# A change to a kernel

A Trainium2 kernel in Tile. Each change is traced through the code before it is run; then its result is given, and at the end why.

## The inputs

From the reference program:

~~~python
kernel_name = 'mk_vit_tower_d2_tok_img256_9cb0e7'
~~~

The reference program's inputs, by name, type and shape:

~~~text
x: float32 [4, 3, 224, 224]
L0_tok_ln1_g: float32 [192]
L0_tok_ln1_b: float32 [192]
L0_tok_W1: float32 [192, 256]
L0_tok_b1: float32 [256]
L0_tok_ln2_g: float32 [256]
L0_tok_ln2_b: float32 [256]
L0_tok_Wp1: float32 [256, 256]
L0_tok_bp1: float32 [256]
L0_tok_lnp_g: float32 [256]
L0_tok_lnp_b: float32 [256]
L0_tok_Wp2: float32 [256, 256]
L0_tok_bp2: float32 [256]
L0_attn_gamma: float32 [256]
L0_attn_beta: float32 [256]
L0_attn_Wq: float32 [256, 256]
L0_attn_Wk: float32 [256, 256]
L0_attn_Wv: float32 [256, 256]
L0_attn_Wg: float32 [256, 256]
L0_attn_bg: float32 [256]
L0_attn_Wo: float32 [256, 256]
L0_attn_bo: float32 [256]
L0_ffn_router_w1: float32 [256, 128]
L0_ffn_router_b1: float32 [128]
L0_ffn_router_w2: float32 [128, 6]
L0_ffn_router_b2: float32 [6]
L0_ffn_expert_w1: float32 [6, 256, 256]
L0_ffn_expert_b1: float32 [6, 256]
L0_ffn_expert_w2: float32 [6, 256, 256]
L0_ffn_expert_b2: float32 [6, 256]
L0_ffn_expert_w3: float32 [6, 256, 256]
L0_ffn_expert_b3: float32 [6, 256]
L1_attn_W_qkv: float32 [256, 768]
L1_attn_b_qkv: float32 [768]
L1_attn_W_out: float32 [256, 256]
L1_attn_b_out: float32 [256]
L1_ffn_sW1: float32 [256, 256]
L1_ffn_sb1: float32 [256]
L1_ffn_sW2: float32 [256, 128]
L1_ffn_sb2: float32 [128]
L1_ffn_sW3: float32 [128, 256]
L1_ffn_sb3: float32 [256]
L1_ffn_eW1: float32 [4, 256, 128]
L1_ffn_eb1: float32 [4, 128]
L1_ffn_eW2: float32 [4, 128, 64]
L1_ffn_eb2: float32 [4, 64]
L1_ffn_eW3: float32 [4, 64, 256]
L1_ffn_eb3: float32 [4, 256]
L1_ffn_gW: float32 [256, 4]
L1_ffn_gb: float32 [4]
~~~

## The kernel

This version passes the check below. Parts that the changes do not touch are left out, as marked.

~~~python
import math
from contextlib import ExitStack
import concourse.bass as bass
import concourse.tile as tile
from concourse import mybir
from concourse.masks import make_identity
from concourse._compat import with_exitstack
F32 = mybir.dt.float32
I32 = mybir.dt.int32
AF = mybir.ActivationFunctionType
ALU = mybir.AluOpType
AX = mybir.AxisListType
P = 128
TT = 112
NI = 4
TPI = 7
NT = NI * TPI
SEQ = TPI * TT
TOK = NI * SEQ
REP = 3
D = 256
PATCH = 8
CH = 3
HP = 28
PD = CH * PATCH * PATCH
KP = PD // 2
GT = 4
GN = GT * TT
HALF = SEQ // 2
E0 = 6
# ... lines 31 to 36 stand in the diff
XROWS = DUMMY + BLK
EW = 6 * D + 4
HEADS = 8
CHEAD = D // HEADS
@with_exitstack
def tile_vit_tower(ctx: ExitStack, tc: tile.TileContext, a: dict, out: bass.AP):
    nc = tc.nc
    const = ctx.enter_context(tc.tile_pool(name="const", bufs=1))
# ... lines 45 to 51 stand in the diff
        return psum.tile([P, 512], F32, tag="ps", name=name)
    turn = [0]
    def copy_out(dst, src):
        turn[0] += 1
        if turn[0] % 2:
            nc.scalar.copy(dst, src)
        else:
            nc.vector.tensor_copy(dst, src)
    def bias_relu(dst, src, bias):
# ... lines 61 to 65 left out
    ident = const.tile([P, P], F32, tag="ident", name="ident")
# ... lines 67 to 71 left out
    ones = const.tile([P, 1], F32, tag="ones", name="ones")
# ... lines 73 to 85 left out
    before = const.tile([TT, TT], F32, tag="before", name="before")
# ... lines 87 to 93 left out
    NQ = QMAX * E0
# ... lines 95 to 102 left out
    blk = const.tile([NQ, NBLK], F32, tag="blk", name="blk")
    for i in range(NBLK):
        nc.vector.memset(blk[:, i : i + 1], float(i))
    shift = const.tile([1, 3, NBLK], F32, tag="shift", name="shift")
    nc.vector.memset(shift, 0.0)
    nc.vector.memset(shift[:, 0, :], float(DUMMY))
    tcol = const.tile([NQ, 4], F32, tag="tcol", name="tcol")
    pt = ps_tile("ptable")
# ... lines 111 to 113 left out
    rows = {}
    plan = []
    def want(key, src, n, width=P):
        rows[key] = sum(k for _, k, _ in plan)
# ... lines 118 to 134 left out
    for src, n, width in plan:
        nc.gpsimd.dma_start(out=stage[r0 : r0 + n, :width], in_=src)
        r0 += n
    cols = const.tile([P, nrows], F32, tag="cols", name="cols")
    def col(key, i=0, n=P):
        return cols[:n, rows[key] + i : rows[key] + i + 1]
    def col2(key):
        return cols[:, rows[key] : rows[key] + 2]
    def spread(pool, key, src, eng=nc.gpsimd):
        n = src.shape[0]
        t = pool.tile([TT, n], F32, tag=key, name=key)
        eng.dma_start(out=t, in_=src.partition_broadcast(TT))
        return t
    def weight(pool, key, src, p=P, eng=nc.sync):
        k, n = src.shape
        t = pool.tile([p, k // p, n], F32, tag=key, name=key)
# ... lines 151 to 160 stand in the diff
    tokp = tok.enter_context(tc.tile_pool(name="tok", bufs=1))
    WID = HP * PATCH
    CY = CH * PATCH
    img = tokp.tile([TT, 32, WID], F32, tag="img", name="img")
    for b in range(NI):
        eng = nc.scalar if b % 2 else nc.sync
        eng.dma_start(
            out=img[b * HP : (b + 1) * HP, :CY, :].rearrange("h (c p) w -> h c (p w)", c=CH),
# ... lines 169 to 176 left out
    dram = ctx.enter_context(tc.tile_pool(name="dram", bufs=1, space=bass.MemoryType.DRAM))
    xrows = dram.tile([XROWS, D], F32, tag="xrows", name="xrows")
    yrows = dram.tile([XROWS, D], F32, tag="yrows", name="yrows")
# ... lines 180 to 210 left out
    def ln_stats(src, n, twice=False):
# ... lines 212 to 227 left out
    def normalised(src, n, twice=False):
# ... lines 229 to 237 left out
            pt = ps_tile("pt")
# ... lines 239 to 243 left out
    def mm_t(n, w, wcols, xT, name, chunks=2):
        pm = ps_tile(name)
# ... lines 246 to 251 left out
    def mm_rows(tiles, xT, w, name, chunks=2):
        pm = ps_tile(name)[:TT].rearrange("p (t d) -> p t d", t=2)
# ... lines 254 to 261 left out
    def halves(tiles):
        return [tiles[i : i + 2] for i in range(0, len(tiles), 2)]
# ... lines 264 to 267 left out
    def turn_patches(k):
        for c in range(2):
            pt = ps_tile("ptp")
            for j in range(GT):
                for g in range(4):
                    nc.tensor.matmul(
                        pt[32 * g : 32 * (g + 1), j * TT : (j + 1) * TT],
                        img[:, :, (k * GT + j) * PATCH + 4 * c + g], ident[:TT, :TT],
                        start=True, stop=True,
                    )
            nc.scalar.copy(
                pT[:, c, :, k * GT : (k + 1) * GT],
# ... lines 280 to 294 stand in the diff
                W1g[:, i, :], W1[:, i, :], gbT[:, i, 0:1], None, ALU.mult
            )
        pw = ps_tile("pbw")[:TT, :D]
        for i in range(2):
            nc.tensor.matmul(pw, bb[:, i, :], W1[:, i, :], start=(i == 0), stop=(i == 1))
        pm = ps_tile("pw1m")[:KP, :D]
        for i in range(2):
            nc.tensor.matmul(
                pm, allones[:KP, :KP], W1g[:, i, :], start=(i == 0), stop=(i == 1)
            )
        nc.vector.tensor_tensor(b1, pw, b1, ALU.add)
        for i in range(2):
# ... lines 307 to 313 stand in the diff
                nc.tensor.matmul(
                    pp[:, i, :], perm[:, half, i].rearrange("p g k -> p (g k)"),
                    W1g[:, half, :], start=(half == 0), stop=(half == 1),
                )
# ... lines 318 to 346 stand in the diff
        nc.vector.tensor_reduce(div4, by4, AX.X, ALU.add)
        by_x = ident[:KP, :KP].rearrange("p (y x c) -> p x c y", x=PATCH, c=CH)
        for half in range(2):
            for i in range(2):
                nc.vector.tensor_copy(
                    perm[:, half, i, :, :CY].rearrange("p g (c y) -> p g c y", c=CH)[
# ... lines 353 to 356 left out
        for k in range(HP // GT):
            if k == 5:
                W1g = first_layer()
# ... lines 360 to 362 left out
        rtok = patch_scales(pst)
# ... lines 364 to 367 left out
    def added(pm_of, dst, bias, stats, scale=None):
# ... lines 369 to 372 left out
        for two in halves(range(GT)):
            pm = pm_of(two)
# ... lines 375 to 400 left out
    def turned_rows(xn, func, g, b):
        xT = tokw.tile([P, 2, GN], F32, tag=f"xT{g}", name=f"xT{g}")
        def put(c, pt):
            nc.scalar.activation(xT[:, c, :], pt, func, scale=col(g, c), bias=col(b, c))
        transposed(xn, GT, put)
        return xT
    second, third = {}, {}
    def tokenize(g):
        if 1 <= g <= len(groups):
            tT = turned_rows(second.pop(g - 1), AF.Identity, "ln2_g", "ln2_b")
        if g >= 2:
# ... lines 412 to 418 stand in the diff
            )
        if 1 <= g <= len(groups):
            y2 = tokw.tile([TT, GT, D], F32, tag="y2", name="y2", bufs=1)
            stats2 = added(
                lambda two: mm_rows(two, lambda c, j: tT[:, c, cut(j, 1)], Wp1, "pwp1"),
# ... lines 424 to 438 left out
    def top2(lg, n, E, w):
        def b(x):
            return x.unsqueeze(2).to_broadcast([TT, n, E])
        def t3(tag, e=E):
            return small.tile([TT, GT, e], F32, tag=f"{tag}{E}", name=tag)[:, :n, :]
        def t2(tag):
            return small.tile([TT, GT], F32, tag=tag, name=tag)[:, :n]
# ... lines 446 to 477 left out
    def centred_weights():
        qkw = Wqkv[:, :, : 2 * D].rearrange("p c (i d) -> p c i d", i=2)
        mean = w1p.tile([P, 2, 2], F32, tag="mean", name="mean")
        nc.vector.tensor_reduce(mean, qkw, AX.X, ALU.add)
        nc.vector.tensor_scalar(mean, mean, 1.0 / D, None, ALU.mult)
        nc.vector.tensor_tensor(
            qkw, qkw, mean.unsqueeze(3).to_broadcast([P, 2, 2, D]), ALU.subtract
        )
        qkb = bqkv[:, : 2 * D].rearrange("p (i d) -> p i d", i=2)
        meanb = w1p.tile([TT, 2], F32, tag="meanb", name="meanb")
        nc.vector.tensor_reduce(meanb, qkb, AX.X, ALU.add)
        nc.vector.tensor_scalar(meanb, meanb, 1.0 / D, None, ALU.mult)
        nc.vector.tensor_tensor(
            qkb, qkb, meanb.unsqueeze(2).to_broadcast([TT, 2, D]), ALU.subtract
        )
    def layer1_weights():
        WvT = w1p.tile([P, 2, D], F32, tag="WvT", name="WvT")
        pt = ps_tile("pwv").rearrange("p (k i) -> p k i", k=2)
# ... lines 496 to 502 left out
        Wvo = w1p.tile([P, 2, D], F32, tag="Wvo", name="Wvo")
        for c in range(2):
# ... lines 505 to 510 left out
            nc.scalar.copy(Wvo[:, c, :], pw)
        bvs = w1p.tile([P, 2, P], F32, tag="bvs", name="bvs")
        for k in range(2):
            nc.vector.tensor_copy(bvs[:, k, :], col("bv", k).to_broadcast([P, P]))
        bvo = w1p.tile([P, D], F32, tag="bvo", name="bvo")
        pw = ps_tile("pbvo")[:, :D]
        for k in range(2):
            nc.tensor.matmul(pw, bvs[:, k, :], Wout[:, k, :], start=(k == 0), stop=(k == 1))
        nc.vector.tensor_copy(bvo, pw)
        bres = bout
# ... lines 521 to 530 stand in the diff
    by_hand = {ENG.DVE, ENG.PE, ENG.Activation}
    qTs, gates, atts, oTs, sums, rows0, turned0, logits0, picked, mixed = ({} for _ in range(10))
    pqs, pgs = {}, {}
    scatters = []
    def q_mm(s, o):
        if s >= NI:
            return
        pqs[s, o] = [
            mm_t(
                HALF, Wq, slice(o * P, (o + 1) * P),
                lambda c: mT[:, c, s * SEQ + i * HALF :][:, :HALF], "pq",
            )
            for i in range(2)
        ]
    def q_copy(s, o):
# ... lines 546 to 552 stand in the diff
        pgs[s, o] = [
            mm_t(
                HALF, Wg, slice(o * P, (o + 1) * P),
                lambda c: mT[:, c, s * SEQ + i * HALF :][:, :HALF], "pg",
            )
            for i in range(2)
        ]
    def gate_act(s, o):
        gate = gates[s, o] = attr.tile([P, SEQ], F32, tag="gate", name="gate")
        for i, pg in enumerate(pgs.pop((s, o))):
            nc.scalar.activation(
                gate[:, i * HALF : (i + 1) * HALF], pg, AF.Tanh, bias=bgh[:, o : o + 1], scale=0.5
            )
    def products(s, o, ts=range(NI)):
        if s >= NI:
            return
# ... lines 569 to 575 stand in the diff
            )
    def weights_of_images(s):
        pl = psum_s.tile([P, 512], F32, tag="pss", name="pl")
        nc.tensor.matmul(
            pl[:, : 2 * NI], headmask, atts[s].rearrange("p o t -> p (o t)"),
            start=True, stop=True,
        )
        plv = pl[:, : 2 * NI].rearrange("p (o t) -> p o t", t=NI)
        w = atts[s] = small.tile([P, 2, NI], F32, tag="att", name="att")
        mx = small.tile([P, 2], F32, tag="mx0", name="mx0")
# ... lines 586 to 593 left out
    def first_value(s, o, n0, n, eng):
        if s not in oTs:
            oTs[s] = attr.tile([P, 2, SEQ], F32, tag="oT", name="oT")
        acc, v, w = oTs[s][:, o, n0 : n0 + n], vT[:, o, n0 : n0 + n], atts[s][:, o, 0:1]
        if eng is nc.scalar:
            nc.scalar.activation(acc, v, AF.Copy, scale=w)
        else:
            nc.vector.tensor_scalar(acc, v, w, None, ALU.mult)
    def values(s, o, n0, n, ts=range(1, NI)):
        acc = oTs[s][:, o, n0 : n0 + n]
        for t in ts:
            nc.vector.scalar_tensor_tensor(
                acc, vT[:, o, t * SEQ + n0 : t * SEQ + n0 + n], atts[s][:, o, t : t + 1], acc,
                ALU.mult, ALU.add,
            )
        if NI - 1 in ts:
            nc.vector.scalar_tensor_tensor(
                acc, gates[s, o][:, n0 : n0 + n], 1.0, acc, ALU.add, ALU.mult
            )
    def attended(s, two):
        if s not in sums:
            sums[s] = [
                small.tile([TT, TPI], F32, tag=tag, name=tag) for tag in ("nm7", "ss7", "r7")
            ]
        nm, ss, r = sums[s]
        pm = mm_rows(two, lambda c, j: oTs[s][:, c, cut(j, 1)], Wo, "pwo")
# ... lines 620 to 631 left out
    def scales_of(u):
        b, j0, n = u
        nm, ss, r = (x[:, j0 : j0 + n] for x in sums[b])
        nc.scalar.activation(r, ss, AF.Sqrt, scale=1.0 / D, bias=eps[:TT])
    def shifts_of(u):
        b, j0, n = u
        nm, ss, r = (x[:, j0 : j0 + n] for x in sums[b])
        nc.vector.reciprocal(r, r)
        nc.vector.tensor_tensor(nm, nm, r, ALU.mult)
    def rows_of_part(u, both=False):
# ... lines 642 to 648 stand in the diff
            if both and j % 2:
                nc.vector.tensor_scalar(dst, src, v, m, ALU.mult, ALU.add)
            else:
                nc.scalar.activation(dst, src, AF.Identity, scale=v, bias=m)
# ... lines 653 to 655 left out
    def turn_part(u, both=False):
        b, j0, n = u
        def put(c, pt):
            dst = xT[:, c, cut(k, m)]
            if both and c:
                nc.vector.tensor_copy(dst, pt)
            else:
                nc.scalar.copy(dst, pt)
        xT = turned0[u] = route.tile([P, 2, SEQ], F32, tag="xT0", name="xT0")
        for k, m in pieces(u):
            transposed(rows0[b][:, j0 + k : j0 + k + m], m, put)
    def router(u):
        xT = turned0[u]
        rT = turned0[u] = route.tile([P, SEQ], F32, tag="rT0", name="rT0")
        for k, m in pieces(u):
            nc.scalar.activation(
                rT[:, cut(k, m)],
                mm_t(m * TT, rw1, slice(0, P), lambda c: xT[:, c, cut(k, m)], "pr"),
                AF.Relu, bias=col("router_b1"),
            )
    def router_logits(u):
        b, j0, n = u
        rT = turned0.pop(u)
        pr = psum_s.tile([P, 512], F32, tag="pss", name="plg")
        for j in range(n):
            nc.tensor.matmul(
                pr[:TT, j * E0 : (j + 1) * E0], rT[:, cut(j, 1)], rw2, start=True, stop=True
            )
        logits0[u] = pr[:TT, : n * E0].rearrange("p (j e) -> p j e", e=E0)
    running = [None]
# ... lines 686 to 727 left out
        running[0] = tiles[:, n, :]
        picked[u] = sel, tiles
        mixed[u] = lg, second
    def count(u):
        b, j0, n = u
        sel, tiles = picked[u]
        pc = psum_s.tile([P, 512], F32, tag="pss", name="pcount")
        out_ = pc[:TT, : n * E0]
        for k in range(2):
            nc.tensor.matmul(
                out_, before, sel[:, k].rearrange("p j e -> p (j e)"), start=(k == 0), stop=False
            )
        nc.tensor.matmul(
            out_, allones, tiles[:, :n, :].rearrange("p j e -> p (j e)"), start=False, stop=True
        )
        picked[u] = sel, out_.rearrange("p (j e) -> p j e", e=E0)
    def send(u):
# ... lines 745 to 752 left out
        place = small.tile([TT, 2, n], F32, tag="place7", name="place7")
        nc.vector.tensor_reduce(place, sel, AX.X, ALU.add)
        nc.vector.tensor_copy(pos[:, :, t0 : t0 + n], place)
        for j in range(n):
            for k in range(2):
                put = nc.gpsimd.indirect_dma_start(
                    out=xrows[:, :],
                    out_offset=bass.IndirectOffsetOnAxis(
                        ap=pos[:, k, t0 + j : t0 + j + 1], axis=0
                    ),
                    in_=rows0[b][:, j0 + j, :], in_offset=None,
# ... lines 764 to 770 stand in the diff
        nc.scalar.activation(second, second, AF.Exp)
    def mix2(u):
        b, j0, n = u
        lg, second = mixed[u]
        z = small.tile([TT, n], F32, tag="z7", name="z7")
        nc.vector.tensor_reduce(z, lg, AX.X, ALU.add)
        nc.vector.reciprocal(z, z)
        nc.vector.scalar_tensor_tensor(second, second, 1.0, z, ALU.subtract, ALU.mult)
        nc.scalar.activation(second, second, AF.Exp)
    def mix3(u):
        b, j0, n = u
        t0 = b * TPI + j0
        lg, second = mixed.pop(u)
        first = wk[:, 0, t0 : t0 + n]
        z = small.tile([TT, n], F32, tag="z7", name="z7")
        nc.vector.tensor_scalar(z, second, 1.0, None, ALU.add)
        nc.vector.reciprocal(first, z)
        nc.vector.tensor_tensor(wk[:, 1, t0 : t0 + n], second, first, ALU.mult)
# ... lines 789 to 801 left out
    def keys_values(g):
        t0 = groups[g][0]
        at = cut(t0, GT)
        def put(c, pt):
# ... lines 806 to 811 left out
        for w, dst in ((Wk, kT), (Wv, vT)):
# ... lines 813 to 821 left out
    with tc.manual_schedule(engines=by_hand):
# ... lines 823 to 826 left out
        for g in range(1, len(groups)):
# ... lines 828 to 831 left out
                    q_copy(0, o)
            t, rest = divmod((g + 1) * GT, TPI)
            if rest < GT and g + 1 < len(groups):
# ... lines 835 to 848 stand in the diff
            gate_act(s, 0)
            if s == 0:
                for o in range(2):
                    products(0, o, [NI - 1])
            else:
                products(s, 1, range(2))
            if u:
                shifts_of(u)
                rows_of_part(u)
# ... lines 858 to 865 stand in the diff
                router(u)
# ... lines 867 to 873 stand in the diff
                mix2(past)
            if u:
                choose(u)
# ... lines 877 to 978 stand in the diff
    eW1 = [weight(fw1, f"eW1_{e}", a["L1_ffn_eW1"][e]) for e in range(E1)]
    eW2 = fw1.tile([P, E1, 64], F32, tag="eW2", name="eW2")
    nc.sync.dma_start(out=eW2, in_=a["L1_ffn_eW2"].rearrange("e k n -> k e n"))
    eW3 = fw1.tile([P, E1 // 2, D], F32, tag="eW3", name="eW3")
    nc.sync.dma_start(out=eW3, in_=a["L1_ffn_eW3"].rearrange("(r i) k n -> (i k) r n", i=2))
    gW = fw1.tile([P, 2, 32], F32, tag="gW", name="gW")
    nc.vector.memset(gW, 0.0)
    nc.sync.dma_start(out=gW[:, :, :E1], in_=a["L1_ffn_gW"].rearrange("(c p) n -> p c n", p=P))
    gb = spread(fw1, "gb", a["L1_ffn_gb"])
    lastb = fw1.tile([P, D], F32, tag="lastb", name="lastb")
    for j in range(GT):
        nc.gpsimd.dma_start(out=lastb[32 * j : 32 * j + E1], in_=a["L1_ffn_eb3"])
        nc.gpsimd.dma_start(
            out=lastb[32 * j + E1 : 32 * j + E1 + 1], in_=a["L1_ffn_sb3"].unsqueeze(0)
        )
# ... lines 994 to 1000 stand in the diff
    xTs, qTs, uks, qks, sums, gs, kvos, stats, ys = ({} for _ in range(9))
    def fetch(u):
        if u >= len(units):
            return
        b, j0, n = units[u]
        y = ys[u] = lina.tile([TT, GT, 2, D], F32, tag="ys", name="ys", bufs=3)
        for j in range(n):
            for k in range(2):
                t = b * TPI + j0 + j
# ... lines 1010 to 1031 left out
    def normalise(u):
# ... lines 1033 to 1041 left out
        for j in range(n):
            nc.vector.tensor_scalar(
                xa[:, j, :D], h[:, t0 + j, :], mv[:, j, 0:1], r[:, j : j + 1],
                ALU.subtract, ALU.mult,
            )
        nc.vector.tensor_tensor(
            h[:, t0 : t0 + n, :], h[:, t0 : t0 + n, :], over(bres, n), ALU.add
        )
    def x_t(u):
# ... lines 1051 to 1163 stand in the diff
                elif j == units[u][2]:
                    normalise(u)
# ... lines 1166 to 1174 stand in the diff
        nc.vector.memset(w, 0.0)
        nc.vector.memset(w[:, :, E1 : E1 + 1], 1.0)
    xns, xT1s, wTs, wbs = {}, {}, {}, {}
# ... lines 1178 to 1180 left out
    def turn_rows(g):
        if g < len(groups):
            xT = xT1s[g] = early.tile([P, 2, GN], F32, tag="xT1", name="xT1")
            transposed(xns.pop(g), GT, lambda c, pt: copy_out(xT[:, c, :], pt))
    def gate(g):
        if g >= len(groups):
            return
        xT = xT1s[g]
        pg = psum_s.tile([P, 512], F32, tag="pss", name="pgate")[:, :TT]
# ... lines 1190 to 1197 left out
        pt = psum_s.tile([P, 512], F32, tag="pss", name="pgT1")[:TT, :P]
# ... lines 1199 to 1204 left out
    def weights_out(g):
        if g >= len(groups):
            return
        pt = psum_s.tile([P, 512], F32, tag="pss", name="pws")[:, :TT]
# ... lines 1209 to 1227 left out
    late = [early]
    lin = linear.enter_context(tc.tile_pool(name="lin", bufs=2, reuse_waits="tile"))
    def q_k(u):
        n = units[u][2]
        xT = xTs[u]
# ... lines 1233 to 1284 left out
        qT = qTs[u] = lin.tile([P, 2, GN], F32, tag="lqT", name="lqT", bufs=3)
# ... lines 1286 to 1288 left out
        pn = psum_s.tile([P, 512], F32, tag="pss", name="pn")
# ... lines 1290 to 1313 left out
        pt = ps_tile("pgT").rearrange("p (i c) -> p i c", i=2)
# ... lines 1315 to 1336 left out
        xT, qT, kvo = xTs.pop(u), qTs.pop(u), kvos[b]
        for two in halves(range(n)):
# ... lines 1339 to 1386 left out
    with tc.tile_pool(name="ffn1", bufs=2) as work:
        late[0] = work
# ... lines 1389 to 1469 left out
~~~

## The check

Each version is built for the chip and then run in the instruction-level simulator with its race detector on. The run must end, and the outputs must be finite and agree with the reference within bounds. A version can fail by a data race, a semaphore race, a deadlock, NaN or inf, wrong values, a read of memory that it has not written, or a refusal by the build. The simulator fills memory that was never written with NaN and refuses most reads of bytes that still belong to an earlier tile. Tile gives a tile its slot at its first write; tiles of one tag take their slots in the order in which the code first writes them, while other ready work may be reordered; a deadlock over slots is found when the kernel is built.

## Change 1, to the kernel above

~~~diff
--- before.py
+++ after.py
@@ -31,6 +31,7 @@
 E1 = 4
 BLK = 256
 NBLK = (2 * TOK - E0) // BLK + E0
+NEARLY = -(-(2 * 2 * SEQ - E0 * (BLK - 1)) // BLK)
 QMAX = -(-TOK // BLK)
 CAP = QMAX * BLK
 DUMMY = E0 * CAP
@@ -45,7 +46,7 @@
     res = ctx.enter_context(tc.tile_pool(name="res", bufs=1))
     small = ctx.enter_context(tc.tile_pool(name="small", bufs=3))
     layer0 = ctx.enter_context(ExitStack())
-    wts = layer0.enter_context(tc.tile_pool(name="wts", bufs=1, side="right"))
+    wts = layer0.enter_context(tc.tile_pool(name="wts", bufs=1))
     psum = ctx.enter_context(tc.tile_pool(name="psum", bufs=7, space=bass.MemoryType.PSUM))
     psum_s = ctx.enter_context(tc.tile_pool(name="psum_s", bufs=1, space=bass.MemoryType.PSUM))
     def ps_tile(name):
@@ -151,10 +152,10 @@
         eng.dma_start(out=t, in_=src.rearrange("(c p) n -> p c n", p=p))
         return t
     attention = ctx.enter_context(ExitStack())
-    attw = attention.enter_context(tc.tile_pool(name="attw", bufs=1))
+    attw = attention.enter_context(tc.tile_pool(name="attw", bufs=1, side="right"))
+    vT = attw.tile([P, 2, TOK], F32, tag="vT", name="vT")
     norm = [None]
-    mid = ctx.enter_context(ExitStack())
-    attr = mid.enter_context(tc.tile_pool(name="attr", bufs=2, side="right"))
+    attr = attention.enter_context(tc.tile_pool(name="attr", bufs=2, side="right"))
     front = ctx.enter_context(ExitStack())
     tokw = front.enter_context(tc.tile_pool(name="tokw", bufs=2, side="right"))
     tok = ctx.enter_context(ExitStack())
@@ -280,15 +281,15 @@
                 pt[:, :GN].rearrange("p (w q) -> p q w", w=GT),
             )
     def first_layer():
-        gbT = tokw.tile([KP, 2, 2], F32, tag="gbT", name="gbT", bufs=1)
+        gbT = tokp.tile([KP, 2, 2], F32, tag="gbT", name="gbT")
         pt = ps_tile("pgb")
         for i in range(2):
             nc.tensor.transpose(
                 pt[:KP, 2 * i : 2 * i + 2], ln1[:, i * KP : (i + 1) * KP], ident[:2, :2]
             )
         nc.vector.tensor_copy(gbT.rearrange("p i k -> p (i k)"), pt[:KP, :4])
-        bb = tokw.tile([KP, 2, TT], F32, tag="bb", name="bb", bufs=1)
-        W1g = tokw.tile([KP, 2, D], F32, tag="W1g", name="W1g", bufs=1)
+        bb = tokp.tile([KP, 2, TT], F32, tag="bb", name="bb")
+        W1g = tokp.tile([KP, 2, D], F32, tag="W1g", name="W1g")
         for i in range(2):
             nc.vector.tensor_copy(bb[:, i, :], gbT[:, i, 1:2].to_broadcast([KP, TT]))
             nc.vector.tensor_scalar(
@@ -307,7 +308,7 @@
             nc.vector.scalar_tensor_tensor(
                 W1g[:, i, :], pm, -1.0 / PD, W1g[:, i, :], ALU.mult, ALU.add
             )
-        Wc = tokw.tile([P, 2, D], F32, tag="Wc", name="Wc", bufs=1)
+        Wc = tokp.tile([P, 2, D], F32, tag="Wc", name="Wc")
         pp = ps_tile("pwc").rearrange("p (i d) -> p i d", i=2)
         for i in range(2):
             for half in range(2):
@@ -318,29 +319,29 @@
         nc.vector.tensor_copy(Wc, pp)
         return Wc
     def patch_scales(st):
-        d = tokw.tile([TT, HP], F32, tag="pd", name="pd", bufs=1)
-        v = tokw.tile([TT, HP], F32, tag="pv", name="pv", bufs=1)
+        d = tokp.tile([TT, HP], F32, tag="pd", name="pd")
+        v = tokp.tile([TT, HP], F32, tag="pv", name="pv")
         nc.vector.tensor_tensor(d, st[:, :, 1], st[:, :, 4], ALU.subtract)
         nc.vector.tensor_tensor(v, st[:, :, 2], st[:, :, 5], ALU.add)
         nc.vector.scalar_tensor_tensor(d, d, PD / 4.0, d, ALU.mult, ALU.mult)
         nc.vector.tensor_tensor(v, v, d, ALU.add)
         nc.scalar.activation(v, v, AF.Sqrt, bias=eps[:TT], scale=1.0 / PD)
         nc.vector.reciprocal(v, v)
-        rr = tokw.tile([TT, 4, HP], F32, tag="rr", name="rr", bufs=1)
+        rr = tokp.tile([TT, 4, HP], F32, tag="rr", name="rr")
         nc.vector.tensor_tensor(
             rr, v.unsqueeze(1).to_broadcast([TT, 4, HP]),
             mod4.unsqueeze(2).to_broadcast([TT, 4, HP]), ALU.mult,
         )
         pr = ps_tile("pr1")[:TT, :NT]
         nc.tensor.matmul(pr, rr.rearrange("p b w -> p (b w)"), div4, start=True, stop=True)
-        rtok = tokw.tile([TT, NT], F32, tag="rtok", name="rtok", bufs=1)
+        rtok = tokp.tile([TT, NT], F32, tag="rtok", name="rtok")
         nc.vector.tensor_copy(rtok, pr)
         return rtok
-    mod4 = tokw.tile([TT, 4], F32, tag="mod4", name="mod4", bufs=1)
-    div4 = tokw.tile([TT, NT], F32, tag="div4", name="div4", bufs=1)
+    mod4 = tokp.tile([TT, 4], F32, tag="mod4", name="mod4")
+    div4 = tokp.tile([TT, NT], F32, tag="div4", name="div4")
     by4 = ident[:TT, :TT].rearrange("p (j b) -> p j b", b=4)
-    perm = tokw.tile([KP, 2, 2, 4, 32], F32, tag="perm", name="perm", bufs=1)
-    pst = tokw.tile([TT, HP, 6], F32, tag="pst", name="pst", bufs=1)
+    perm = tokp.tile([KP, 2, 2, 4, 32], F32, tag="perm", name="perm")
+    pst = tokp.tile([TT, HP, 6], F32, tag="pst", name="pst")
     with tc.manual_schedule(engines={mybir.EngineType.DVE, mybir.EngineType.PE}):
         nc.vector.memset(perm, 0.0)
         nc.vector.tensor_reduce(mod4, by4.rearrange("p j b -> p b j"), AX.X, ALU.add)
@@ -412,7 +413,7 @@
             sT = turned_rows(third.pop(g - 2), AF.Silu, "lnp_g", "lnp_b")
         if g < len(groups):
             t0 = groups[g][0]
-            y = tokw.tile([TT, GT, D], F32, tag="y", name="y", bufs=1)
+            y = tokp.tile([TT, GT, D], F32, tag="y", name="y")
             stats = added(
                 lambda two: mm_rows(two, lambda c, j: pTf[:, c, cut(t0 + j, 1)], W1g, "pw1"),
                 y, b1, True, lambda j: rtok[:, t0 + j : t0 + j + 1],
@@ -521,10 +522,13 @@
         nc.vector.tensor_tensor(bres, bout, bvo[:TT], ALU.add)
         return Wvo, bvo, bres
     scale = REP / math.sqrt(CHEAD) / math.sqrt(REP * SEQ)
-    att = attention.enter_context(tc.tile_pool(name="att", bufs=1, reuse_waits="tile"))
-    kT = att.tile([P, 2, TOK], F32, tag="kT", name="kT")
-    mT = att.tile([P, 2, TOK], F32, tag="mT", name="mT")
-    vT = att.tile([P, 2, TOK], F32, tag="vT", name="vT")
+    keys = layer0.enter_context(tc.tile_pool(name="keys", bufs=1, reuse_waits="tile"))
+    kq = keys.tile([P, 2 * TOK + 4 * SEQ], F32, tag="kq", name="kq")
+    kT = kq[:, : 2 * TOK].rearrange("p (c n) -> p c n", c=2)
+    qT2 = kq[:, 2 * TOK :].rearrange("p (s c n) -> p s c n", s=2, c=2)
+    att = ctx.enter_context(ExitStack())
+    attm = att.enter_context(tc.tile_pool(name="attm", bufs=2, reuse_waits="tile"))
+    mT = attm.tile([P, 2, TOK], F32, tag="mT", name="mT", bufs=1)
     bgh = small.tile([P, 2], F32, tag="bgh", name="bgh", bufs=1)
     nc.vector.tensor_scalar(bgh, col2("bg"), 0.5, None, ALU.mult)
     ENG = mybir.EngineType
@@ -546,7 +550,7 @@
         if s >= NI:
             return
         if o == 0:
-            qTs[s] = attr.tile([P, 2, SEQ], F32, tag="qT", name="qT")
+            qTs[s] = qT2[:, s % 2]
         for i, pq in enumerate(pqs.pop((s, o))):
             nc.scalar.copy(qTs[s][:, o, i * HALF : (i + 1) * HALF], pq)
     def gate_mm(s, o):
@@ -569,7 +573,7 @@
         if s not in atts:
             atts[s] = small.tile([P, 2, NI], F32, tag="part", name="part")
         for t in ts:
-            prod = attr.tile([P, SEQ], F32, tag="prod", name="prod")
+            prod = attm.tile([P, SEQ], F32, tag="prod", name="prod")
             nc.vector.scalar_tensor_tensor(
                 prod, qTs[s][:, o, :], 1.0, kT[:, o, t * SEQ : (t + 1) * SEQ],
                 ALU.mult, ALU.mult, accum_out=atts[s][:, o, t : t + 1],
@@ -642,7 +646,7 @@
         b, j0, n = u
         nm, ss, r = sums[b]
         if j0 == 0:
-            rows0[b] = route.tile([TT, TPI, D], F32, tag="xn0", name="xn0", bufs=4)
+            rows0[b] = route.tile([TT, TPI, D], F32, tag="xn0", name="xn0", bufs=3)
         for j in range(j0, j0 + n):
             dst, src = rows0[b][:, j, :], h[:, b * TPI + j, :]
             m, v = nm[:, j : j + 1], r[:, j : j + 1]
@@ -764,7 +768,54 @@
                 )
                 tc.declare_no_dep(put.ins, group="scatter", reason="distinct rows")
                 tc.add_to_no_dep_group("scatter", put.ins)
+                if b >= 2:
+                    tc.declare_no_dep(put.ins, group="early block", reason="distinct rows")
+                    tc.add_to_no_dep_group("late scatter", put.ins)
                 scatters.append(put.ins.name)
+    def rows_in_all():
+        often = small.tile([TT, QMAX, E0], F32, tag="often", name="often", bufs=1)
+        nc.vector.tensor_copy(often, running[0].unsqueeze(1).to_broadcast([TT, QMAX, E0]))
+        pn = psum_s.tile([P, 512], F32, tag="pss", name="ptotal")[:NQ, :1]
+        nc.tensor.matmul(
+            pn, often.rearrange("p q e -> p (q e)"), ones[:TT], start=True, stop=True
+        )
+        return pn
+    def numbered(these):
+        pp = psum_s.tile([P, 512], F32, tag="pss", name="pplace")[:NQ, :1]
+        nc.tensor.matmul(pp, before[:NQ, :NQ], these, start=True, stop=True)
+        place = small.tile([NQ, 1], F32, tag="place", name="place", bufs=1)
+        nc.vector.tensor_copy(place, pp)
+        return place
+    def meta_of(these, place, n):
+        here = small.tile([NQ, NBLK], F32, tag="here", name="here", bufs=1)[:, :n]
+        nc.vector.tensor_scalar(here, blk[:, :n], place, these, ALU.is_equal, ALU.mult)
+        pm = psum_s.tile([P, 512], F32, tag="pss", name="pmeta")
+        for k in range(3):
+            nc.tensor.matmul(
+                pm[:1, k * n : (k + 1) * n], tcol[:, k + 1 : k + 2], here, start=True, stop=True
+            )
+        meta = small.tile([1, 3, n], I32, tag=f"meta{n}", name="meta", bufs=1)
+        nc.vector.tensor_tensor(
+            meta, pm[:1, : 3 * n].rearrange("r (k i) -> r k i", k=3), shift[:, :, :n], ALU.add
+        )
+        return meta
+    metas = {}
+    taken = small.tile([NQ, 1], F32, tag="taken", name="taken", bufs=1)
+    def early_blocks():
+        pn = rows_in_all()
+        full = small.tile([NQ, 1], F32, tag="full", name="full", bufs=1)
+        nc.vector.scalar_tensor_tensor(
+            full, pn, -float(BLK), tcol[:, 0:1], ALU.add, ALU.is_ge
+        )
+        place = numbered(full)
+        nc.vector.tensor_scalar(taken, place, float(NEARLY), full, ALU.is_lt, ALU.mult)
+        metas[0] = meta_of(full, place, NEARLY)
+    def later_blocks():
+        pn = rows_in_all()
+        used = small.tile([NQ, 1], F32, tag="used", name="used", bufs=1)
+        nc.vector.tensor_tensor(used, pn, tcol[:, 0:1], ALU.is_gt)
+        nc.vector.tensor_tensor(used, used, taken, ALU.subtract)
+        metas[1] = meta_of(used, numbered(used), NBLK - NEARLY)
     def mix1(u):
         lg, second = mixed[u]
         nc.scalar.activation(lg, lg, AF.Exp)
@@ -835,14 +886,14 @@
                 for o in range(2):
                     products(0, o, [t - 1])
     front.close()
-    route = mid.enter_context(tc.tile_pool(name="route", bufs=1, side="right", reuse_waits="tile"))
+    route = attention.enter_context(
+        tc.tile_pool(name="route", bufs=1, side="right", reuse_waits="tile")
+    )
     junk = route.tile([TT, D], F32, tag="junk", name="junk")
     with tc.manual_schedule(engines=by_hand):
-        for s in range(NI):
+        for s in range(NI - 1):
             u = (s - 1, 0, TPI) if s else None
             past = (s - 2, 0, TPI) if s >= 2 else None
-            last = s == NI - 1
-            cols_ = [(0, GN), (GN, SEQ - GN)] if last else [(0, SEQ)]
             if u:
                 scales_of(u)
             gate_mm(s, 0)
@@ -858,8 +909,8 @@
                 products(s, 1, range(2, NI))
                 turn_part(u)
             weights_of_images(s)
-            first_value(s, 0, *cols_[0], nc.vector)
-            first_value(s, 1, *cols_[0], nc.scalar)
+            first_value(s, 0, 0, SEQ, nc.vector)
+            first_value(s, 1, 0, SEQ, nc.scalar)
             if past:
                 mix1(past)
             if u:
@@ -867,7 +918,7 @@
                 router_logits(u)
             gate_mm(s, 1)
             gate_act(s, 1)
-            values(s, 0, *cols_[0])
+            values(s, 0, 0, SEQ)
             q_mm(s + 1, 0)
             q_copy(s + 1, 0)
             if past:
@@ -877,102 +928,232 @@
                 count(u)
             q_mm(s + 1, 1)
             q_copy(s + 1, 1)
-            values(s, 1, *cols_[0], range(1, 3))
+            values(s, 1, 0, SEQ, range(1, 3))
             if u:
                 send(u)
             if past:
                 mix3(past)
-            values(s, 1, *cols_[0], range(3, NI))
-            if not last:
-                products(s + 1, 0, range(2))
-                for k, two in enumerate(halves(range(TPI))):
-                    attended(s, two)
-                    if k < 2:
-                        products(s + 1, 0, [2 + k])
-                continue
-            ua, ub = (s, 0, GT), (s, GT, TPI - GT)
-            for o in range(2):
-                first_value(s, o, *cols_[1], nc.scalar)
-            values(s, 0, *cols_[1], range(1, 3))
-            attended(s, [0, 1])
-            values(s, 0, *cols_[1], range(3, NI))
-            attended(s, [2, 3])
-            scales_of(ua)
-            values(s, 1, *cols_[1], range(1, 3))
-            shifts_of(ua)
-            rows_of_part(ua)
-            values(s, 1, *cols_[1], range(3, NI))
-            turn_part(ua)
-            attended(s, [4, 5])
-            attended(s, [6])
-    attention.close()
-    w1p = ctx.enter_context(tc.tile_pool(name="w1p", bufs=1, reuse_waits="tile"))
-    Wqkv = weight(w1p, "Wqkv", a["L1_attn_W_qkv"])
-    Wout = weight(w1p, "Wout", a["L1_attn_W_out"])
-    bqkv = spread(w1p, "bqkv", a["L1_attn_b_qkv"], nc.sync)
-    bout = spread(w1p, "bout", a["L1_attn_b_out"], nc.sync)
-    meta = w1p.tile([1, 3, NBLK], I32, tag="meta", name="meta")
+            values(s, 1, 0, SEQ, range(3, NI))
+            products(s + 1, 0, range(2))
+            for k, two in enumerate(halves(range(TPI))):
+                attended(s, two)
+                if k < 2:
+                    products(s + 1, 0, [2 + k])
+            if s == 2:
+                early_blocks()
+    ewf, work, scattered = [None], [None], len(scatters)
+    own, rowof, inT, hid2, h1s = ({} for _ in range(5))
+    def meta(k, i):
+        return metas[0][0:1, k, i : i + 1] if i < NEARLY else (
+            metas[1][0:1, k, i - NEARLY : i - NEARLY + 1]
+        )
+    def load(i):
+        if i >= NBLK:
+            return
+        row = rowof[i] = nc.sync.value_load(meta(0, i), min_val=0, max_val=DUMMY)
+        x = inT[i] = work[0].tile([P, 2, D], F32, tag="xb", name="xb", bufs=4)
+        get = nc.sync.dma_start(
+            out=x, in_=xrows[bass.ds(row, BLK), :].rearrange("(t p) d -> p t d", p=P)
+        )
+        if i < NEARLY:
+            tc.declare_no_dep(get.ins, group="late scatter", reason="distinct rows")
+            tc.add_to_no_dep_group("early block", get.ins)
+        for name in scatters[: scattered if i < NEARLY else None]:
+            tc.add_manual_dep(
+                get.ins, name,
+                mybir.DependencyInfo(
+                    mybir.DependencyClass.Sync, mybir.DependencyReason.DATA
+                ),
+                reason="rows scattered",
+            )
+    def own_weights(i):
+        if i >= NBLK:
+            return
+        off = nc.vector.value_load(meta(1, i), min_val=0, max_val=(E0 - 1) * EW)
+        w = own[i] = work[0].tile([P, EW], F32, tag="own", name="own")
+        nc.vector.tensor_copy(w, ewf[0][:, bass.ds(off, EW)])
+    def turned(i):
+        if i >= NBLK:
+            return
+        x = inT.pop(i)
+        pt = ps_tile("ptb").rearrange("p (c n) -> p c n", c=2)
+        for c in range(2):
+            for t in range(2):
+                nc.tensor.transpose(
+                    pt[:, c, t * P : (t + 1) * P], x[:, t, c * P : (c + 1) * P], ident
+                )
+        xT = inT[i] = work[0].tile([P, 2, BLK], F32, tag="xTb", name="xTb")
+        nc.scalar.copy(xT, pt)
+    def hidden(i, k):
+        w = own[i]
+        src = inT.pop(i) if k == 0 else h1s.pop(i)
+        wm = w[:, k * 2 * D : (k + 1) * 2 * D].rearrange("p (c n) -> p c n", c=2)
+        dst = work[0].tile([P, 2, BLK], F32, tag=f"hb{k}", name=f"hb{k}")
+        for o in range(2):
+            pm = ps_tile("pb")[:, :BLK]
+            for c in range(2):
+                nc.tensor.matmul(
+                    pm, wm[:, c, o * P : (o + 1) * P], src[:, c, :],
+                    start=(c == 0), stop=(c == 1),
+                )
+            b = w[:, 6 * D + 2 * k + o : 6 * D + 2 * k + o + 1]
+            if o == 0 or i < NEARLY:
+                nc.scalar.activation(dst[:, o, :], pm, AF.Relu, bias=b)
+            else:
+                nc.vector.tensor_scalar(dst[:, o, :], pm, b, 0.0, ALU.add, ALU.max)
+        (hid2 if k else h1s)[i] = dst
+    def rows_back(i):
+        src, w = hid2.pop(i), own.pop(i)
+        wm = w[:, 4 * D : 6 * D].rearrange("p (c n) -> p c n", c=2)
+        pm = ps_tile("pyb").rearrange("p (t d) -> p t d", t=2)
+        for t in range(2):
+            for c in range(2):
+                nc.tensor.matmul(
+                    pm[:, t, :], src[:, c, t * P : (t + 1) * P], wm[:, c, :],
+                    start=(c == 0), stop=(c == 1),
+                )
+        off = nc.vector.value_load(meta(2, i), min_val=0, max_val=(E0 - 1) * D)
+        y = work[0].tile([P, 2, D], F32, tag="yb", name="yb")
+        nc.vector.tensor_tensor(
+            y, pm, eb3[:, bass.ds(off, D)].unsqueeze(1).to_broadcast([P, 2, D]), ALU.add
+        )
+        put = nc.sync.dma_start(
+            out=yrows[bass.ds(rowof.pop(i), BLK), :].rearrange("(t p) d -> p t d", p=P), in_=y
+        )
+        tc.declare_no_dep(put.ins, group="fetched", reason="other rows")
+    s = NI - 1
+    past, u, ua, ub = (s - 2, 0, TPI), (s - 1, 0, TPI), (s, 0, GT), (s, GT, TPI - GT)
+    rest = (GN, SEQ - GN)
     with tc.manual_schedule(engines=by_hand):
+        scales_of(u)
+        gate_mm(s, 0)
+        gate_mm(s, 1)
+        gate_act(s, 0)
+        products(s, 1, range(2))
+        shifts_of(u)
+        rows_of_part(u)
+        products(s, 1, range(2, NI))
+        turn_part(u)
+        gate_act(s, 1)
+    att.close()
+    work[0] = layer0.enter_context(tc.tile_pool(name="blocks", bufs=2, reuse_waits="tile"))
+    ew = keys.tile([P, E0, EW], F32, tag="kq", name="ew")
+    ewf[0] = ew.rearrange("p e n -> p (e n)")
+    for e in range(E0):
+        for i, name in enumerate(("expert_w1", "expert_w2", "expert_w3")):
+            nc.sync.dma_start(
+                out=ew[:, e, i * 2 * D : (i + 1) * 2 * D].rearrange("p (c n) -> p c n", c=2),
+                in_=a[f"L0_ffn_{name}"][e].rearrange("(c p) n -> p c n", p=P),
+            )
+    eb3 = work[0].tile([P, E0 * D], F32, tag="eb3", name="eb3", bufs=1)
+    nc.gpsimd.dma_start(
+        out=eb3, in_=a["L0_ffn_expert_b3"].rearrange("e n -> (e n)").partition_broadcast(P)
+    )
+    with tc.manual_schedule(engines=by_hand | {ENG.SP}):
+        for i in range(4):
+            load(i)
+        weights_of_images(s)
+        first_value(s, 0, 0, GN, nc.vector)
+        first_value(s, 1, 0, GN, nc.scalar)
+        mix1(past)
+        router(u)
+        router_logits(u)
+        values(s, 0, 0, GN)
+        mix2(past)
+        choose(u)
+        count(u)
+        values(s, 1, 0, GN, range(1, 3))
+        send(u)
+        mix3(past)
+        for o in range(2):
+            first_value(s, o, *rest, nc.scalar)
+        values(s, 1, 0, GN, range(3, NI))
+        for i in (0, 1):
+            b = cols[:, rows[f"eb{i + 1}_0"] :][:, : 2 * E0].rearrange("p (e r) -> p e r", r=2)
+            nc.vector.tensor_copy(ew[:, :, 6 * D + 2 * i : 6 * D + 2 * i + 2], b)
+        turned(0)
+        values(s, 0, *rest, range(1, 3))
+        attended(s, [0, 1])
+        values(s, 0, *rest, range(3, NI))
+        attended(s, [2, 3])
+        own_weights(0)
+        scales_of(ua)
+        hidden(0, 0)
+        values(s, 1, *rest, range(1, 3))
+        own_weights(1)
+        turned(1)
+        hidden(0, 1)
+        shifts_of(ua)
+        rows_of_part(ua)
+        values(s, 1, *rest, range(3, NI))
+        hidden(1, 0)
+        rows_back(0)
+        load(4)
+        turn_part(ua)
+        attended(s, [4, 5])
+        attended(s, [6])
+        router(ua)
         scales_of(ub)
-        router(ua)
+        own_weights(2)
+        turned(2)
+        hidden(1, 1)
         shifts_of(ub)
         rows_of_part(ub, both=True)
         router_logits(ua)
         turn_part(ub, both=True)
+        choose(ua)
+        hidden(2, 0)
+        rows_back(1)
+        load(5)
+        count(ua)
         router(ub)
-        choose(ua)
-        count(ua)
+        own_weights(3)
+        turned(3)
+        hidden(2, 1)
         send(ua)
         router_logits(ub)
-        centred_weights()
+        hidden(3, 0)
+        rows_back(2)
+        load(6)
         choose(ub)
+        own_weights(4)
+        turned(4)
+        hidden(3, 1)
         count(ub)
+        hidden(4, 0)
+        rows_back(3)
         send(ub)
-        often = small.tile([TT, QMAX, E0], F32, tag="often", name="often", bufs=1)
-        nc.vector.tensor_copy(often, running[0].unsqueeze(1).to_broadcast([TT, QMAX, E0]))
-        pn = psum_s.tile([P, 512], F32, tag="pss", name="ptotal")
-        nc.tensor.matmul(
-            pn[:NQ, :1], often.rearrange("p q e -> p (q e)"), ones[:TT], start=True, stop=True
-        )
-        used = small.tile([NQ, 1], F32, tag="used", name="used", bufs=1)
-        nc.vector.tensor_tensor(used, pn[:NQ, :1], tcol[:, 0:1], ALU.is_gt)
-        pp = psum_s.tile([P, 512], F32, tag="pss", name="pplace")
-        nc.tensor.matmul(pp[:NQ, :1], before[:NQ, :NQ], used, start=True, stop=True)
-        place = small.tile([NQ, 1], F32, tag="place", name="place", bufs=1)
-        nc.vector.tensor_copy(place, pp[:NQ, :1])
-        here = small.tile([NQ, NBLK], F32, tag="here", name="here", bufs=1)
-        nc.vector.tensor_scalar(here, blk, place, used, ALU.is_equal, ALU.mult)
-        pm = psum_s.tile([P, 512], F32, tag="pss", name="pmeta")
-        for k in range(3):
-            nc.tensor.matmul(
-                pm[:1, k * NBLK : (k + 1) * NBLK], tcol[:, k + 1 : k + 2], here,
-                start=True, stop=True,
-            )
-        nc.vector.tensor_tensor(
-            meta, pm[:1, : 3 * NBLK].rearrange("r (k i) -> r k i", k=3), shift, ALU.add
-        )
-        Wvo, bvo, bres = layer1_weights()
+        own_weights(5)
+        turned(5)
+        hidden(4, 1)
+        later_blocks()
+        hidden(5, 0)
+        rows_back(4)
+        own_weights(6)
+        turned(6)
+        load(7)
+        load(8)
+        hidden(5, 1)
+        hidden(6, 0)
+        rows_back(5)
+        load(9)
+        hidden(6, 1)
         for v in (u, ua, ub):
             mix1(v)
         for v in (u, ua, ub):
             mix2(v)
         for v in (u, ua, ub):
             mix3(v)
-    mid.close()
-    ewp = layer0.enter_context(
-        tc.tile_pool(name="ewp", bufs=1, side="right", reuse_waits="tile")
+    assert NEARLY == 7
+    attention.close()
+    w1p = ctx.enter_context(tc.tile_pool(name="w1p", bufs=1, side="right", reuse_waits="tile"))
+    Wqkv = weight(w1p, "Wqkv", a["L1_attn_W_qkv"])
+    Wout = weight(w1p, "Wout", a["L1_attn_W_out"])
+    bqkv = spread(w1p, "bqkv", a["L1_attn_b_qkv"], nc.sync)
+    bout = spread(w1p, "bout", a["L1_attn_b_out"], nc.sync)
+    fw1 = ctx.enter_context(
+        tc.tile_pool(name="ffn1w", bufs=1, side="right", reuse_waits="tile")
     )
-    ew = ewp.tile([P, E0, EW], F32, tag="ew", name="ew")
-    for e in range(E0):
-        for i, name in enumerate(("expert_w1", "expert_w2", "expert_w3")):
-            nc.sync.dma_start(
-                out=ew[:, e, i * 2 * D : (i + 1) * 2 * D].rearrange("p (c n) -> p c n", c=2),
-                in_=a[f"L0_ffn_{name}"][e].rearrange("(c p) n -> p c n", p=P),
-            )
-    for i in (0, 1):
-        b = cols[:, rows[f"eb{i + 1}_0"] :][:, : 2 * E0].rearrange("p (e r) -> p e r", r=2)
-        nc.vector.tensor_copy(ew[:, :, 6 * D + 2 * i : 6 * D + 2 * i + 2], b)
-    fw1 = ctx.enter_context(tc.tile_pool(name="ffn1w", bufs=1, reuse_waits="tile"))
     sW1 = weight(fw1, "sW1", a["L1_ffn_sW1"])
     sW2 = weight(fw1, "sW2", a["L1_ffn_sW2"])
     sW3 = weight(fw1, "sW3", a["L1_ffn_sW3"])
@@ -994,7 +1175,9 @@
     units = [(b, j0, n) for b in range(NI) for j0, n in ((0, 4), (4, 3))]
     XW = D + 8
     linear = ctx.enter_context(ExitStack())
-    lina = linear.enter_context(tc.tile_pool(name="lina", bufs=2, reuse_waits="tile"))
+    lina = linear.enter_context(
+        tc.tile_pool(name="lina", bufs=2, side="right", reuse_waits="tile")
+    )
     xas = [lina.tile([TT, GT, XW], F32, tag=f"xa{i}", name=f"xa{i}", bufs=1) for i in range(4)]
     for xa in xas:
         nc.gpsimd.memset(xa[:, :, D : D + 2], 1.0)
@@ -1051,113 +1234,32 @@
         n = units[u][2]
         xT = xTs[u] = lina.tile([P, 2, GN], F32, tag="lxT", name="lxT", bufs=4)
         transposed(xas[u % 4], n, lambda c, pt: copy_out(xT[:, c, : n * TT], pt))
-    work = layer0.enter_context(
-        tc.tile_pool(name="blocks", bufs=2, side="right", reuse_waits="tile")
-    )
-    own = {i: work.tile([P, EW], F32, tag="own", name="own") for i in range(2)}
-    eb3 = work.tile([P, E0 * D], F32, tag="eb3", name="eb3", bufs=1)
-    nc.gpsimd.dma_start(
-        out=eb3, in_=a["L0_ffn_expert_b3"].rearrange("e n -> (e n)").partition_broadcast(P)
-    )
-    ewf = ew.rearrange("p e n -> p (e n)")
-    rowof, inT, hid2 = {}, {}, {}
-    def load(i):
-        if i >= NBLK:
-            return
-        row = rowof[i] = nc.sync.value_load(
-            meta[0:1, 0, i : i + 1], min_val=0, max_val=DUMMY
-        )
-        x = inT[i] = work.tile([P, 2, D], F32, tag="xb", name="xb", bufs=4)
-        get = nc.sync.dma_start(
-            out=x, in_=xrows[bass.ds(row, BLK), :].rearrange("(t p) d -> p t d", p=P)
-        )
-        for name in scatters:
-            tc.add_manual_dep(
-                get.ins, name,
-                mybir.DependencyInfo(
-                    mybir.DependencyClass.Sync, mybir.DependencyReason.DATA
-                ),
-                reason="rows scattered",
-            )
-    def turned(i):
-        if i >= NBLK:
-            return
-        off = nc.vector.value_load(
-            meta[0:1, 1, i : i + 1], min_val=0, max_val=(E0 - 1) * EW
-        )
-        if i not in own:
-            own[i] = work.tile([P, EW], F32, tag="own", name="own")
-        w = own[i]
-        nc.vector.tensor_copy(w, ewf[:, bass.ds(off, EW)])
-        x = inT.pop(i)
-        pt = ps_tile("ptb").rearrange("p (c n) -> p c n", c=2)
-        for c in range(2):
-            for t in range(2):
-                nc.tensor.transpose(
-                    pt[:, c, t * P : (t + 1) * P], x[:, t, c * P : (c + 1) * P], ident
-                )
-        xT = inT[i] = work.tile([P, 2, BLK], F32, tag="xTb", name="xTb")
-        nc.scalar.copy(xT, pt)
-    def hidden(i, k, src):
-        w = own[i]
-        wm = w[:, k * 2 * D : (k + 1) * 2 * D].rearrange("p (c n) -> p c n", c=2)
-        dst = work.tile([P, 2, BLK], F32, tag=f"hb{k}", name=f"hb{k}")
-        for o in range(2):
-            pm = ps_tile("pb")[:, :BLK]
-            for c in range(2):
-                nc.tensor.matmul(
-                    pm, wm[:, c, o * P : (o + 1) * P], src[:, c, :],
-                    start=(c == 0), stop=(c == 1),
-                )
-            b = w[:, 6 * D + 2 * k + o : 6 * D + 2 * k + o + 1]
-            if o == 0:
-                nc.scalar.activation(dst[:, o, :], pm, AF.Relu, bias=b)
-            else:
-                nc.vector.tensor_scalar(dst[:, o, :], pm, b, 0.0, ALU.add, ALU.max)
-        return dst
-    def rows_back(i):
-        src, w = hid2.pop(i), own.pop(i)
-        wm = w[:, 4 * D : 6 * D].rearrange("p (c n) -> p c n", c=2)
-        pm = ps_tile("pyb").rearrange("p (t d) -> p t d", t=2)
-        for t in range(2):
-            for c in range(2):
-                nc.tensor.matmul(
-                    pm[:, t, :], src[:, c, t * P : (t + 1) * P], wm[:, c, :],
-                    start=(c == 0), stop=(c == 1),
-                )
-        off = nc.vector.value_load(
-            meta[0:1, 2, i : i + 1], min_val=0, max_val=(E0 - 1) * D
-        )
-        y = work.tile([P, 2, D], F32, tag="yb", name="yb")
-        nc.vector.tensor_tensor(
-            y, pm, eb3[:, bass.ds(off, D)].unsqueeze(1).to_broadcast([P, 2, D]), ALU.add
-        )
-        put = nc.sync.dma_start(
-            out=yrows[bass.ds(rowof.pop(i), BLK), :].rearrange("(t p) d -> p t d", p=P), in_=y
-        )
-        tc.declare_no_dep(put.ins, group="fetched", reason="other rows")
     after = {}
     for u, (b, j0, n) in enumerate(units[:3]):
         last = (b * TPI + j0 + n) * TT
-        after[u] = min(NBLK, E0 * -(-last // BLK)) - 1
+        most = {2: 8, 4: 18}.get(-(-last // BLK), NBLK)
+        after[u] = min(NBLK, NEARLY + most) - 1
     assert after[0] < after[1] < after[2] == NBLK - 1
     with tc.manual_schedule(engines={mybir.EngineType.DVE, mybir.EngineType.SP}):
-        for i in range(3):
-            load(i)
-        turned(0)
-        for i in range(NBLK + 1):
+        own_weights(NEARLY)
+        turned(NEARLY)
+        for i in range(NEARLY, NBLK + 1):
             if i < NBLK:
                 load(i + 3)
-                h1 = hidden(i, 0, inT.pop(i))
-            if i:
-                rows_back(i - 1)
+                hidden(i, 0)
+            rows_back(i - 1)
+            own_weights(i + 1)
             turned(i + 1)
             if i < NBLK:
-                hid2[i] = hidden(i, 1, h1)
+                hidden(i, 1)
+            if i == NEARLY + 1:
+                centred_weights()
+            if i == NEARLY + 3:
+                Wvo, bvo, bres = layer1_weights()
             for u in range(3):
                 if i - 1 == after[u]:
                     fetch(u)
-            for u, wait in ((0, 4), (1, 3)):
+            for u, wait in ((0, 4), (1, 2)):
                 j = i - 1 - after[u] - wait
                 if 0 <= j < units[u][2]:
                     stats_one(u, j)
@@ -1166,9 +1268,7 @@
             if i - 1 == after[0] + 10:
                 x_t(0)
     layer0.close()
-    early = ctx.enter_context(
-        tc.tile_pool(name="ffn1a", bufs=2, side="right", reuse_waits="tile")
-    )
+    early = ctx.enter_context(tc.tile_pool(name="ffn1a", bufs=2, reuse_waits="tile"))
     norm[0] = early
     ws = [early.tile([TT, GT, 32], F32, tag=f"ws{i}", name=f"ws{i}", bufs=1) for i in range(2)]
     for w in ws:
~~~

### Trace

1. Hunks in order.
- Constant `NEARLY` added.
- `wts` moves to the left side; `attw` moves right and holds `vT`; `attr` and `route` join `attention`; `mid` goes.
- Tokenizer tiles move from `tokw` to `tokp`.
- New pool `keys`, tile `kq` (tag "kq") holding `kT` and `qT2`; new pool `attm` holding `mT` and `prod`.
- `xn0` bufs 4 to 3.
- Scatters with `b >= 2` join "late scatter", exempt from "early block".
- `early_blocks`/`later_blocks` build `metas[0]`, `metas[1]`, `taken`.
- Image loop runs s = 0..2; the last image is interleaved with blocks 0..6; `ew` reuses tag "kq"; `blocks` opens after `att.close()`.
- `w1p`, `ffn1w`, `lina` move right; `after` is recomputed; the block loop starts at `NEARLY`; `ffn1a` moves left.

2. Constants. SEQ = 784, TOK = 3136, QMAX = 13, CAP = 3328, DUMMY = 19968, NQ = 78, NBLK = 6266 // 256 + 6 = 30. NEARLY = ceil((3136 − 1530)/256) = ceil(6.27) = 7, so `assert NEARLY == 7` holds. Two images place 3136 rows over 6 experts, and at most 255 per expert lie outside full blocks, so at least 7 full blocks exist.

3. What has run when `early_blocks` is called at s = 2? `send(u)` ran with u = image 0 (s = 1) and image 1 (s = 2). `running[0]` was last set by `choose` of image 1. `scattered = len(scatters)` is 2·7·2 = 28 entries. `full` = (pn − 256 ≥ `tcol[:, 0]`). The old test `pn > tcol[:,0]` reads that column as the block's start row; the lines filling `tcol` are left out. `place` counts earlier full blocks, and `taken` = full and place < 7. Later scatters go to positions at or above the running count, outside any full block, so the no-dep claim is true of the data. Loads 7 onward depend on all scatters, since `load(7)` is written after `send(ub)`.

4. `later_blocks`: used − taken has at most 30 − 7 = 23 blocks, matching `NBLK - NEARLY`. `pm[:1, :69]` fits a bank. `shift[:, :, :n]` adds DUMMY where no block matches. `here` has bufs=1: the first is read by three matmuls before the second is written. Each `pm` matmul has `start=True` on disjoint columns and nothing accumulates; the Trainium skill, page "PSUM — Partial Sum Buffer", says the first-matmul flag clears bits and leaves data, so all three parts survive.

5. `after`: unit 0 ends at token 448 → 2 → most 8 → after 14. Unit 1 ends at 784 → 4 → 18 → after 24. Unit 2 ends at 1232 → 5 → after 29. The assert holds. Is 8 a true bound? Blocks are numbered by partition of NQ. `often` is laid out (q e), so q is major. Unit 0 needs blocks q ≤ 1: 12 at most. The taken blocks are the first 7 full ones in that order. An untaken q ≤ 1 block ranked below the 7th taken was not full early. If the 7th taken has q ≤ 1, 7 of 12 are taken and 5 remain. Otherwise each unfilled q ≤ 1 block stays. All rows in one or two experts: each token picks two distinct experts, so an expert holds at most 1568 rows early, 6 full blocks. With two experts at 1568, the taken are q0, q1, q2 of both plus one; q ≤ 1 taken is 4, leaving 8. The bound 8 is met. For q ≤ 3: 24 blocks, two experts take 7, leaving 17; 18 covers it.

6. Unit 0 tokens sit at positions below 448 in each expert, so q ≤ 1 is right; unit 1 below 784, q ≤ 3. Stats timing: unit 0, i = 19..22 stats, 23 normalise, `x_t(0)` at i = 25. Unit 1 (n = 3): fetch at i = 25, stats i = 27..29, normalise i = 30, the last trip; hence wait 2. `bres` is set at i = 10, before `normalise(0)`.

7. Tag "kq", one slot: `kq` is 9408 floats = 37632 B; `ew` is 6·1540 = 9240 floats = 36960 B. The `ew` DMAs need `kq` released. Its last readers, `products(3, 1, ...)`, are in the block before. The DMAs are on SP, written before the manual block whose SP order begins with `load(0)`; `load` needs `metas[0]` and the 28 scatters, none of which depend on `ew`. No cycle. The bias columns are written by `tensor_copy` before `own_weights(0)`.

8. `qT2[:, s % 2]`: q of s+1 is written while products of s, o = 1 have been written earlier in code; q(s+2) overwrites half s%2 after all products of s. Tile tracks these on one tile.

9. `xn0` with 3 slots. Images 0, 1, 2 take them; image 3 (`rows_of_part(ua)`) needs image 0's, read last by scatters at s = 1. Closed.

10. Slots in the interleaved block.
- `xb`, 4 slots: loads 0..3; `load(4)` after `turned(0)`, `load(5)`, `load(6)` likewise. `load(7)`, `load(8)`, `load(9)` after `turned(6)`; loop i = 7 loads 10 after `turned(7)`; last load 29 at i = 26.
- `own`, 2 slots: `own_weights(2)` follows `rows_back(0)`, (3) follows (1), up to (6) after (4). `own_weights(7)` follows `rows_back(5)`; at i = 7 `rows_back(6)` precedes `own_weights(8)`.
- `hb1`: block 6 is held until `rows_back(6)`, block 7 takes the other slot. 
- SP order: `rows_back(0)` store precedes `load(4)`; `load(7)` waits on `metas[1]`, whose DVE work precedes `rows_back(5)` and does not need SP beyond earlier entries.

11. `pss`, one bank. `plg` of ua is written, then read by `choose(ua)`; between lie `turn_part(ub)` on tag "ps". `pcount` of ua is read by `send(ua)` before `router_logits(ub)`. `plg` ub → `choose(ub)` → `count(ub)` → `send(ub)` → `later_blocks`. DVE work placed between (`own_weights`, `rows_back`) needs PE work that is earlier in PE order. At s = 2 `early_blocks` follows `send`, and `pl` of s = 3 follows `meta`.

12. `route` single slots: `xT0` of ua is read by `router(ua)` before `turn_part(ub)`; `rT0` of ua by `router_logits(ua)` before `router(ub)`. `router(u)` precedes `turn_part(ua)`. `gate`, 2 slots: both s = 3 gates replace s = 2's, fully read. Mixed tiles: `mix3(past)` follows `choose(u)`, then u, ua, ub are live: three, as `small` has bufs=3; the tags in `choose` are left out.

13. Pool nesting. Left: const, res, small, wts, `tokp` (closed in left-out lines), keys, attm, then blocks after `att.close()`; all closed by `layer0.close()`, then `ffn1a`. Right: attw, attr, tokw (closed), route; `attention.close()` empties it; then w1p, ffn1w, lina. `lin` and `ffn1` open left above `ffn1a`. Last-in-first-out on each side as printed.

14. Space cannot be totalled: `res`, `wts` and `const` are left out. During attention `qT` moved into `kq` and `xn0` loses 7168 B. With `blocks`: about 12.3 + 8 + 4 + 8 + 4 + 6 = 42 KiB replaces `attm` (31 KiB), beside `xn0` shrinking.

15. DRAM: `yrows` stores at register rows go to distinct blocks, apart from DUMMY repeats ordered by tile tracking; stores after `fetch` are exempt by "fetched", valid under step 5. Early loads read `xrows` at a dynamic row while late indirect scatters write other rows.

16. Weighing. No certain fault is found. The riskiest access is the early `load` against late scatters, closed by `full` selecting only finished blocks and by the manual deps on `scatters[:scattered]`. Possible failures in order: space at build, a slot deadlock in unseen `choose` tags, a flagged DRAM race. The forecast is a pass.

Verdict before the run: it passes the check (chance of passing: 62 in 100).

### Result

The version passed the check. It also gave the right result on a Trainium2 chip.

## Why change 1 passed

A near version read memory that it had not written, or went out of bounds:

~~~text
RuntimeError: Attempt to read data for sbuf tensor xa1_3397 (id: 386) accessed memory that's potentially conflicting with
  - xn0_2744 (line 649, id: 303)
~~~

From that version to this one:

~~~diff
--- before.py
+++ after.py
@@ -1260,5 +1260,5 @@
                 if i - 1 == after[u]:
                     fetch(u)
-            for u, wait in ((0, 4), (1, 3)):
+            for u, wait in ((0, 4), (1, 2)):
                 j = i - 1 - after[u] - wait
                 if 0 <= j < units[u][2]:
~~~

The near version broke in the schedule of `normalise` in the block loop, which ends at i = `NBLK` = 30. The rule comes from the code: `normalise(u)` runs only when `j = i - 1 - after[u] - wait` equals `units[u][2]`, so `after[u] + wait + n + 1` must not exceed 30.

The change moves `after[1]` from min(30, 6·4) − 1 = 23 to min(30, 7 + 18) − 1 = 24. With n = 3, the line `((0, 4), (1, 2))` gives 24 + 2 + 3 + 1 = 30, the last trip. The original `(1, 3)` was safe because 23 + 3 + 3 + 1 = 30.

The near version kept `(1, 3)` with 24 and needs i = 31. Its three `stats_one(1, j)` calls run at i = 28..30, and this loop never calls `normalise(1)`. The write to `xa[:, j, :D]` is lost, and the `memset` covers only `D : D + 2`. The message names `xa1` and `xn0`: `lina` opens on the right, where `route` held `xn0`. The reader is not named. On a chip that version would likely read stale rows and miss the `bres` add (not run).

The trace in hindsight. The forecast was right. Step 6 decided it, placing `normalise(1)` at i = 30, although step 16 ranked another access as riskiest.

Step 5 is false in "two experts take 7, leaving 17" as the worst case. With early counts 1568, 548 and four of 255, the seven taken include one q = 4 block; six have q ≤ 3, leaving 18. As a count of untaken q ≤ 3 blocks, 18 can be reached, so it still covers the case, with no margin.

Steps 3 and 5 rested on left-out `tcol` and `before` lines, step 12 on `choose` tags, step 13 on the closing of `tokp`; step 15 guessed the ordering of DUMMY stores. Step 13 is false in "all closed by `layer0.close()`": `const`, `res` and `small` are entered on `ctx` and stay open, and of the pools listed `layer0` holds only `wts`, `keys` and `blocks`. The build settles space and slot deadlock. The simulator flagged no DRAM race for these inputs.

To carry over. When a change moves the trip on which staged work is triggered inside a fixed-length loop, as `after[u]` here, recompute the trip of each final stage and confirm that it still falls inside the range. A stage that drops off the end leaves its tile unwritten for later readers, unless something else wrote it before.
